# DLRM tower: deferring the hi/lo split of the dot products, moving the weight loads to the sync queue and the W1 split into the first pair

A Trainium2 kernel in raw Bass, reviewed for correctness before it was run.

## The reference

~~~python
import numpy as np
import jax
import jax.numpy as jnp
def _softmax(x, axis=-1):
    return jax.nn.softmax(x, axis=axis)
def _gelu(x):
    return jax.nn.gelu(x, approximate=True)
def _silu(x):
    return jax.nn.silu(x)
def _sigmoid(x):
    return jax.nn.sigmoid(x)
def _layernorm(x, axis=-1, eps=1e-05):
    m = jnp.mean(x, axis=axis, keepdims=True)
    v = jnp.var(x, axis=axis, keepdims=True)
    return (x - m) / jnp.sqrt(v + eps)
def _scatter_add(tgt, idx, src, axis=0):
    return tgt.at[idx].add(src)
def _segment_sum(src, seg, n):
    return jax.ops.segment_sum(src, seg, n)
kernel_name = 'mk_dlrm_tower_d1_rec_r8_ec299b'
def setup_inputs(seed: int=0):
    np.random.seed(seed)
    _w = jnp.asarray
    def _rec_inputs():
        import jax
        import jax.numpy as jnp
        _tk = jax.random.key(seed)
        ids = jnp.stack([jax.random.randint(jax.random.fold_in(_tk, 200 + f), (2048,), 0, v, jnp.int32) for f, v in enumerate([1250, 1250, 1250, 12500, 12500, 12500, 1000, 12500, 125000, 1000, 1000, 1250, 1000, 1250, 1000, 1000, 1000, 12500, 1000, 1250, 1250, 12500, 12500, 12500, 1000, 1000])], axis=1)
        tbl_0 = 0.05 * jax.random.normal(jax.random.fold_in(_tk, 500 + 0), (1250, 128), jnp.float32)
        tbl_1 = 0.05 * jax.random.normal(jax.random.fold_in(_tk, 500 + 1), (1250, 128), jnp.float32)
        tbl_2 = 0.05 * jax.random.normal(jax.random.fold_in(_tk, 500 + 2), (1250, 128), jnp.float32)
        tbl_3 = 0.05 * jax.random.normal(jax.random.fold_in(_tk, 500 + 3), (12500, 128), jnp.float32)
        tbl_4 = 0.05 * jax.random.normal(jax.random.fold_in(_tk, 500 + 4), (12500, 128), jnp.float32)
        tbl_5 = 0.05 * jax.random.normal(jax.random.fold_in(_tk, 500 + 5), (12500, 128), jnp.float32)
        tbl_6 = 0.05 * jax.random.normal(jax.random.fold_in(_tk, 500 + 6), (1000, 128), jnp.float32)
        tbl_7 = 0.05 * jax.random.normal(jax.random.fold_in(_tk, 500 + 7), (12500, 128), jnp.float32)
        tbl_8 = 0.05 * jax.random.normal(jax.random.fold_in(_tk, 500 + 8), (125000, 128), jnp.float32)
        tbl_9 = 0.05 * jax.random.normal(jax.random.fold_in(_tk, 500 + 9), (1000, 128), jnp.float32)
        tbl_10 = 0.05 * jax.random.normal(jax.random.fold_in(_tk, 500 + 10), (1000, 128), jnp.float32)
        tbl_11 = 0.05 * jax.random.normal(jax.random.fold_in(_tk, 500 + 11), (1250, 128), jnp.float32)
        tbl_12 = 0.05 * jax.random.normal(jax.random.fold_in(_tk, 500 + 12), (1000, 128), jnp.float32)
        tbl_13 = 0.05 * jax.random.normal(jax.random.fold_in(_tk, 500 + 13), (1250, 128), jnp.float32)
        tbl_14 = 0.05 * jax.random.normal(jax.random.fold_in(_tk, 500 + 14), (1000, 128), jnp.float32)
        tbl_15 = 0.05 * jax.random.normal(jax.random.fold_in(_tk, 500 + 15), (1000, 128), jnp.float32)
        tbl_16 = 0.05 * jax.random.normal(jax.random.fold_in(_tk, 500 + 16), (1000, 128), jnp.float32)
        tbl_17 = 0.05 * jax.random.normal(jax.random.fold_in(_tk, 500 + 17), (12500, 128), jnp.float32)
        tbl_18 = 0.05 * jax.random.normal(jax.random.fold_in(_tk, 500 + 18), (1000, 128), jnp.float32)
        tbl_19 = 0.05 * jax.random.normal(jax.random.fold_in(_tk, 500 + 19), (1250, 128), jnp.float32)
        tbl_20 = 0.05 * jax.random.normal(jax.random.fold_in(_tk, 500 + 20), (1250, 128), jnp.float32)
        tbl_21 = 0.05 * jax.random.normal(jax.random.fold_in(_tk, 500 + 21), (12500, 128), jnp.float32)
        tbl_22 = 0.05 * jax.random.normal(jax.random.fold_in(_tk, 500 + 22), (12500, 128), jnp.float32)
        tbl_23 = 0.05 * jax.random.normal(jax.random.fold_in(_tk, 500 + 23), (12500, 128), jnp.float32)
        tbl_24 = 0.05 * jax.random.normal(jax.random.fold_in(_tk, 500 + 24), (1000, 128), jnp.float32)
        tbl_25 = 0.05 * jax.random.normal(jax.random.fold_in(_tk, 500 + 25), (1000, 128), jnp.float32)
        _rk = jax.random.fold_in(_tk, 7)
        r_dense_features = -0.000520686 + 1.00062 * jax.random.normal(jax.random.fold_in(_rk, 101), (2048, 128), jnp.float32)
        W_top1 = 0.0405887 * jax.random.normal(jax.random.fold_in(_tk, 801), (607, 512), jnp.float32)
        W_top2 = 0.0441942 * jax.random.normal(jax.random.fold_in(_tk, 802), (512, 256), jnp.float32)
        W_top3 = 0.0625 * jax.random.normal(jax.random.fold_in(_tk, 803), (256, 1), jnp.float32)
        b_top1 = jnp.zeros((512,), jnp.float32)
        b_top2 = jnp.zeros((256,), jnp.float32)
        return (r_dense_features, ids, tbl_0, tbl_1, tbl_2, tbl_3, tbl_4, tbl_5, tbl_6, tbl_7, tbl_8, tbl_9, tbl_10, tbl_11, tbl_12, tbl_13, tbl_14, tbl_15, tbl_16, tbl_17, tbl_18, tbl_19, tbl_20, tbl_21, tbl_22, tbl_23, tbl_24, tbl_25, W_top1, b_top1, W_top2, b_top2, W_top3)
    r_dense_features, ids, tbl_0, tbl_1, tbl_2, tbl_3, tbl_4, tbl_5, tbl_6, tbl_7, tbl_8, tbl_9, tbl_10, tbl_11, tbl_12, tbl_13, tbl_14, tbl_15, tbl_16, tbl_17, tbl_18, tbl_19, tbl_20, tbl_21, tbl_22, tbl_23, tbl_24, tbl_25, W_top1, b_top1, W_top2, b_top2, W_top3 = _rec_inputs()
    def _L0_rec_setup():
        import jax, jax.numpy as jnp
        import numpy as np
        B, F, D = (2048, 26, 128)
        key = jax.random.key(seed)
        k1, k2 = jax.random.split(key)
        dense_features = jax.random.normal(k1, (B, D), dtype=jnp.float32)
        sparse_values = jax.random.normal(k2, (B, F, D), dtype=jnp.float32)
        return {'dense_features': dense_features, 'sparse_values': sparse_values}
    _L0_rec_all = _L0_rec_setup()
    _L0_rec_in = {k: v for k, v in _L0_rec_all.items() if k in ()}
    del _L0_rec_all
    return {'r_dense_features': r_dense_features, 'ids': ids, 'tbl_0': tbl_0, 'tbl_1': tbl_1, 'tbl_2': tbl_2, 'tbl_3': tbl_3, 'tbl_4': tbl_4, 'tbl_5': tbl_5, 'tbl_6': tbl_6, 'tbl_7': tbl_7, 'tbl_8': tbl_8, 'tbl_9': tbl_9, 'tbl_10': tbl_10, 'tbl_11': tbl_11, 'tbl_12': tbl_12, 'tbl_13': tbl_13, 'tbl_14': tbl_14, 'tbl_15': tbl_15, 'tbl_16': tbl_16, 'tbl_17': tbl_17, 'tbl_18': tbl_18, 'tbl_19': tbl_19, 'tbl_20': tbl_20, 'tbl_21': tbl_21, 'tbl_22': tbl_22, 'tbl_23': tbl_23, 'tbl_24': tbl_24, 'tbl_25': tbl_25, 'W_top1': W_top1, 'b_top1': b_top1, 'W_top2': W_top2, 'b_top2': b_top2, 'W_top3': W_top3}
def reference(r_dense_features, ids, tbl_0, tbl_1, tbl_2, tbl_3, tbl_4, tbl_5, tbl_6, tbl_7, tbl_8, tbl_9, tbl_10, tbl_11, tbl_12, tbl_13, tbl_14, tbl_15, tbl_16, tbl_17, tbl_18, tbl_19, tbl_20, tbl_21, tbl_22, tbl_23, tbl_24, tbl_25, W_top1, b_top1, W_top2, b_top2, W_top3):
    import jax
    import jax.numpy as jnp
    def _L0_rec_ref(dense_features, sparse_values):
        import jax, jax.numpy as jnp
        import numpy as np
        B, F, D = (2048, 26, 128)
        sd = jnp.einsum('bfd,bd->bf', sparse_values, dense_features)
        ss = jnp.einsum('bfd,bgd->bfg', sparse_values, sparse_values)
        iu, ju = jnp.triu_indices(F, k=1)
        pairs = ss[:, iu, ju]
        return jnp.concatenate([dense_features, sd, pairs], axis=1)
    e = jnp.stack([tbl_0[ids[:, 0]], tbl_1[ids[:, 1]], tbl_2[ids[:, 2]], tbl_3[ids[:, 3]], tbl_4[ids[:, 4]], tbl_5[ids[:, 5]], tbl_6[ids[:, 6]], tbl_7[ids[:, 7]], tbl_8[ids[:, 8]], tbl_9[ids[:, 9]], tbl_10[ids[:, 10]], tbl_11[ids[:, 11]], tbl_12[ids[:, 12]], tbl_13[ids[:, 13]], tbl_14[ids[:, 14]], tbl_15[ids[:, 15]], tbl_16[ids[:, 16]], tbl_17[ids[:, 17]], tbl_18[ids[:, 18]], tbl_19[ids[:, 19]], tbl_20[ids[:, 20]], tbl_21[ids[:, 21]], tbl_22[ids[:, 22]], tbl_23[ids[:, 23]], tbl_24[ids[:, 24]], tbl_25[ids[:, 25]]], axis=1)
    z = _L0_rec_ref(r_dense_features, e)
    z = z.reshape(z.shape[0], -1)
    h = jnp.concatenate([z, r_dense_features], axis=1)
    h = jnp.maximum(h @ W_top1 + b_top1, 0.0)
    h = jnp.maximum(h @ W_top2 + b_top2, 0.0)
    y = h @ W_top3
    return y
_drawn_inputs = setup_inputs
def setup_inputs(seed=0):
    import zlib
    import numpy as np
    out = dict(_drawn_inputs(seed))
    spreads = {'b_top1': (0.0, 0.1), 'b_top2': (0.0, 0.1)}
    factors = {}
    for name, (base, spread) in spreads.items():
        noise = np.random.default_rng([zlib.crc32(name.encode()), seed]).standard_normal(out[name].shape)
        drawn = base * np.exp(spread * noise) if base else spread * noise
        out[name] = jnp.asarray(drawn.astype(out[name].dtype))
    for name, factor in factors.items():
        out[name] = (out[name] * factor).astype(out[name].dtype)
    return out
~~~

## The kernel before

This version passed the check below.

~~~python
from contextlib import ExitStack
import numpy as np
import concourse.bass as bass
from concourse import mybir
P = 128
QUAD = 32
TILES = 2
CHUNK = 4
GROUP = 4
GROUPS_PER_UNIT = 16
ROWS_AT_MOST = 1024
SLOTS = 4
ON_CHIP = (14, 15, 16, 24, 25)
DMA = 16
CHUNK_VECTORS = [[0, 1, 2, 3], [4, 5, 6, 7], [8, 9, 10, 11], [17, 18, 19, 20], [21, 22, 23], [12, 13, 26]]
DOT_BLOCKS = {0: (0, 1), 1: (2, 3)}
STEPS = [("transpose 0", 0), ("transpose 0", 1), ("look up", 0), ("look up", 1), ("layer 1", 0), ("transpose 0", 2),
         ("look up", 2), ("layer 1", 1), ("transpose 0", 3), ("look up", 3), ("transpose 0", 4), ("look up", 4),
         ("transpose 0", 5), ("layer 1", 2), ("gram", 0), ("layer 1", 3),
         ("transpose 1", 0), ("transpose 1", 1), ("gram", 1), ("transpose 1", 2), ("transpose 1", 3), ("layer 2", 0),
         ("transpose 1", 4), ("transpose 1", 5), ("layer 2", 1), ("gram", 2), ("layer 3", 0), ("gram", 3)]
BUILD_AHEAD = {("transpose 1", 4): 0, ("layer 3", 0): 1}
def runs_of(vectors):
    runs = []
    for n, v in enumerate(vectors):
        if runs and v == runs[-1][0] + runs[-1][1]:
            runs[-1][1] += 1
        else:
            runs.append([v, 1, n])
    return runs
def dlrm_tower(nc, table, dense, ids, ids_t, W1, b1, W2, b2, W3, out):
    fp32, fp32r, int32 = mybir.dt.float32, mybir.dt.float32r, mybir.dt.int32
    ALU, ACT = mybir.AluOpType, mybir.ActivationFunctionType
    B, F = ids.shape
    D = dense.shape[1]
    N1, N2 = W2.shape
    V = F + 1
    KT = -(-F // 4)
    last_rows = (F - 4 * (KT - 1)) * QUAD
    NS = P * TILES
    PAIRS = B // NS
    UNITS = P // (GROUP * GROUPS_PER_UNIT)
    C1, C2 = N1 // P, N2 // P
    first_pair_row = D + F
    last_dense_row = first_pair_row + F * (F - 1) // 2
    WEIGHT_DMAS = 6 + (F - 1) + 4
    gathered = [f for f in range(F) if f not in ON_CHIP]
    sources = gathered + [F]
    G, X = len(gathered), len(ON_CHIP)
    TR = table[ON_CHIP[0]].shape[0]
    M = ROWS_AT_MOST // P
    TP = TR // M
    assert all(table[f].shape[0] == TR for f in ON_CHIP) and TP * M == TR
    CHUNKS = len(CHUNK_VECTORS)
    assert sorted(sum(CHUNK_VECTORS, [])) == sources
    fills = [step for step in STEPS if step[0] in ("look up", "transpose 0", "transpose 1")]
    FILLS = len(fills)
    assert FILLS == X + 2 * CHUNKS
    def fill_no(p, kind, n):
        at = p * FILLS + fills.index((kind, n))
        return at % 2, at // 2
    def last_fill(p, h, b):
        kinds = (f"transpose {h}", "look up")
        return max(fill_no(p, *fill)[1] for fill in fills if fill[0] in kinds and fill_no(p, *fill)[0] == b)
    with ExitStack() as ctx:
        def sb(name, shape, dt=fp32):
            return ctx.enter_context(nc.sbuf_tensor(name, shape, dt))
        def sem(name):
            return ctx.enter_context(nc.semaphore(name))
        ids_sb = sb("ids_sb", [P, SLOTS, F], int32)
        rows = sb("rows", [P, SLOTS, G, D])
        dense_rows = sb("dense_rows", [P, TILES, D])
        ids_wide = sb("ids_wide", [TP, X, NS], int32)
        row_id = sb("row_id", [TP, M], int32)
        onehot = sb("onehot", [TP, 2, M, NS], fp32r)
        table_hi = sb("table_hi", [TP, X, M, D], fp32r)
        table_lo = sb("table_lo", [TP, X, M, D], fp32r)
        vecs = sb("vecs", [D, NS, QUAD])
        dots = sb("dots", [P, KT + 1, NS])
        dots_hi = sb("dots_hi", [P, KT + 1, NS], fp32r)
        dots_lo = sb("dots_lo", [P, KT + 1, NS], fp32r)
        h1 = sb("h1", [P, C1, NS])
        h2 = sb("h2", [P, C2, NS])
        y = sb("y", [QUAD + 1, PAIRS // 2, NS])
        w1_hi = sb("w1_hi", [P, KT + 1, N1], fp32r)
        w1_lo = sb("w1_lo", [P, KT + 1, N1], fp32r)
        w2 = sb("w2", [P, C1, N2])
        w3 = sb("w3", [P, C2])
        bias1 = sb("bias1", [P, C1])
        bias2 = sb("bias2", [P, C2])
        ident = sb("ident", [P, P])
        staging = [dots[0:TP].rearrange("p k s -> p (k s)")[:, s * M * D:(s + 1) * M * D] for s in range(2)]
        w1 = rows[:, 2:4].rearrange("p s g d -> p (s g d)")[:, 0:(KT + 2) * N1].rearrange("p (k n) -> p k n", n=N1)
        fill_ps = [ctx.enter_context(nc.psum_tensor(f"fill_ps{b}", [P, CHUNK, P], fp32)) for b in range(2)]
        gram_ps = ctx.enter_context(nc.psum_tensor("gram_ps", [P, GROUPS_PER_UNIT, P], fp32))
        mlp_ps = [ctx.enter_context(nc.psum_tensor(f"mlp_ps{b}", [P, 2, NS], fp32)) for b in range(2)]
        looked_up = [fill_ps[b][:].rearrange("d v s -> d (v s)")[:, 0:NS] for b in range(2)]
        ids_landed = [sem(f"ids_landed{s}") for s in range(SLOTS)]
        dense_landed = [sem(f"dense_landed{h}") for h in range(TILES)]
        rows_landed = [sem(f"rows_landed{s}") for s in range(SLOTS)]
        gathers_begun = sem("gathers_begun")
        ids_wide_landed = sem("ids_wide_landed")
        table_landed = [sem(f"table_landed{s}") for s in range(2)]
        table_hi_ready = sem("table_hi_ready")
        table_lo_ready = sem("table_lo_ready")
        weights_landed = sem("weights_landed")
        w1_zeroed = sem("w1_zeroed")
        w1_summed = sem("w1_summed")
        w1_hi_ready = sem("w1_hi_ready")
        w1_lo_ready = sem("w1_lo_ready")
        ident_zeroed = sem("ident_zeroed")
        ident_ready = sem("ident_ready")
        row_id_ready = sem("row_id_ready")
        pads_zeroed = sem("pads_zeroed")
        onehot_ready = sem("onehot_ready")
        filled = [sem(f"filled{b}") for b in range(2)]
        moved = [sem(f"moved{b}") for b in range(2)]
        gram_ready = sem("gram_ready")
        dots_moved = [sem(f"dots_moved{e}") for e in range(2)]
        split_hi = sem("split_hi")
        split_lo = sem("split_lo")
        dots_padded = sem("dots_padded")
        layer1_ready = sem("layer1_ready")
        h1_ready = sem("h1_ready")
        layer2_ready = sem("layer2_ready")
        h2_ready = sem("h2_ready")
        y_ps_ready = sem("y_ps_ready")
        y_moved = sem("y_moved")
        out_written = sem("out_written")
        ids_of = ids.rearrange("(q s p) f -> q s p f", s=SLOTS, p=P)
        dense_of = dense.rearrange("(i h p) d -> i h p d", h=TILES, p=P)
        def run_pairs(engine, pair):
            pair(0, 0, first=True)
            with engine.Fori(0, PAIRS // 2 - 1) as q:
                pair(q, 1)
                pair(q + 1, 0)
            pair(PAIRS // 2 - 1, 1, last=True)
        def before(q, p):
            return (q, 0) if p else (q - 1, 1)
        def after(q, p):
            return (q + 1, 0) if p else (q, 1)
        def move_fill(copy, b, kind, n):
            if kind == "look up":
                return copy(vecs[:, :, ON_CHIP[n]], looked_up[b])
            h = int(kind[-1])
            for f, m, at in runs_of(CHUNK_VECTORS[n]):
                last = copy(vecs[:, h * P:(h + 1) * P, f:f + m].rearrange("d s v -> d v s"), fill_ps[b][:, at:at + m, :])
                if f + m == V:
                    last = copy(dots[:, KT, h * P:(h + 1) * P], fill_ps[b][:, at + m - 1, :])
            return last
        def move_dots(copy, blocks, h, u):
            at = h * P + u * GROUP * GROUPS_PER_UNIT
            for s in blocks:
                for r in range(4):
                    n = len(range(r, F, 4))
                    last = copy(
                        dots[r * QUAD:(r + 1) * QUAD, 0:n, at + s:at + GROUP * GROUPS_PER_UNIT:GROUP]
                        .rearrange("f k g -> f g k"),
                        gram_ps[s * QUAD:(s + 1) * QUAD, :, s * F + r:(s + 1) * F:4])
            return last
        block = ctx.enter_context(nc.Block())
        @block.sync
        def _(sp):
            for s in range(SLOTS):
                sp.dma_start(ids_sb[:, s, :], ids_of[0, s]).then_inc(ids_landed[s], DMA)
                if s < TILES:
                    sp.dma_start(dense_rows[:, s, :], dense_of[0, s]).then_inc(dense_landed[s], DMA)
                if s < 2:
                    sp.dma_start(staging[s], table[ON_CHIP[s]].rearrange("(p m) d -> p (m d)", m=M)).then_inc(table_landed[s], DMA)
            sp.dma_start(ids_wide[:], ids_t[:, 0:NS].partition_broadcast(TP)).then_inc(ids_wide_landed, DMA)
            for x in range(2, X):
                sp.wait_ge(table_lo_ready, x - 1)
                sp.dma_start(staging[x % 2], table[ON_CHIP[x]].rearrange("(p m) d -> p (m d)", m=M)).then_inc(table_landed[x % 2], DMA)
            def load_pair(i, p, q_of_slots):
                if q_of_slots is not None:
                    for s in (2 * p, 2 * p + 1):
                        sp.wait_ge(rows_landed[s], q_of_slots * (G * DMA))
                        sp.dma_start(ids_sb[:, s, :], ids_of[bass.ds(q_of_slots, 1), s].rearrange("o p f -> (o p) f")).then_inc(ids_landed[s], DMA)
                sp.wait_ge(onehot_ready, i * X)
                cols = ids_t[:, i * NS:(i + 1) * NS] if isinstance(i, int) else ids_t[:, bass.ds(i * NS, NS)]
                sp.dma_start(ids_wide[:], cols.partition_broadcast(TP)).then_inc(ids_wide_landed, DMA)
                for h in range(TILES):
                    (q, pp) = (0, 0) if isinstance(i, int) else before(q_of_slots, p)
                    b, no = fill_no(pp, f"transpose {h}", CHUNKS - 1)
                    sp.wait_ge(filled[b], q * FILLS + (no + 1))
                    tile = dense_of[i, h] if isinstance(i, int) else dense_of[bass.ds(i, 1), h].rearrange("o p d -> (o p) d")
                    sp.dma_start(dense_rows[:, h, :], tile).then_inc(dense_landed[h], DMA)
            load_pair(1, 1, None)
            with sp.Fori(1, PAIRS // 2) as q:
                for p in range(2):
                    load_pair(2 * q + p, p, q)
            sp.wait_ge(y_moved, PAIRS)
            out_of = out.rearrange("(q p s) o -> p (o q) s", p=2, s=NS)
            for p in range(2):
                sp.dma_start(out_of[p:p + 1], y[p * QUAD:p * QUAD + 1]).then_inc(out_written, DMA)
            sp.wait_ge(out_written, 2 * DMA)
        @block.gpsimd
        def _(pool):
            nc.gpsimd.memset(ident[:], 0.0).then_inc(ident_zeroed, 1)
            pool.wait_ge(ident_zeroed, 1)
            nc.gpsimd.affine_select(out=ident[:], in_=ident[:], compare_op=ALU.not_equal, fill=1.0,
                                    base=0, pattern=[[-1, P]], channel_multiplier=1).then_inc(ident_ready, 1)
            nc.gpsimd.iota(row_id[:], pattern=[[1, M]], base=0, channel_multiplier=M).then_inc(row_id_ready, 1)
            def gather(s):
                for n, f in enumerate(gathered):
                    nc.gpsimd.indirect_dma_start(
                        out=rows[:, s, n, :], out_offset=None, in_=table[f],
                        in_offset=bass.IndirectOffsetOnAxis(ap=ids_sb[:, s, f:f + 1], axis=0),
                    ).then_inc(rows_landed[s], DMA)
            for s in range(SLOTS):
                if s == 2:
                    pool.wait_ge(w1_lo_ready, 1)
                pool.wait_ge(ids_landed[s], DMA)
                gather(s)
            with pool.Fori(1, PAIRS // 2) as q:
                for s in range(SLOTS):
                    pool.wait_ge(ids_landed[s], (q + 1) * DMA)
                    b, no = fill_no(s // 2, f"transpose {s % 2}", CHUNKS - 1)
                    pool.wait_ge(filled[b], (q - 1) * FILLS + (no + 1))
                    pool.sem_inc(gathers_begun, 1)
                    gather(s)
        @block.scalar
        def _(act):
            def copy(out_ap, in_ap):
                return nc.scalar.activation(out_ap, in_ap, ACT.Copy)
            def relu1(q, p, b):
                act.wait_ge(layer1_ready, (2 * q + p) * 2 + (b + 1))
                for c in (2 * b, 2 * b + 1):
                    last = nc.scalar.activation(h1[:, c, :], mlp_ps[b][:, c % 2, :], ACT.Relu, bias=bias1[:, c:c + 1])
                last.then_inc(h1_ready, 1)
            def relu2(q, p):
                act.wait_ge(layer2_ready, 2 * q + (p + 1))
                for m in range(C2):
                    last = nc.scalar.activation(h2[:, m, :], mlp_ps[m][:, 0, :], ACT.Relu, bias=bias2[:, m:m + 1])
                last.then_inc(h2_ready, 1)
            def split(q, p, h):
                for e in range(2):
                    act.wait_ge(dots_moved[e], (2 * q + p) * (TILES * UNITS) + ((h + 1) * UNITS))
                tile = slice(h * P, (h + 1) * P)
                copy(dots_hi[:, :, tile], dots[:, :, tile]).then_inc(split_hi, 1)
            def pair(q, p, first=False, last=False):
                for kind, n in STEPS:
                    if (kind, n) in fills:
                        b, no = fill_no(p, kind, n)
                        if b == 1:
                            act.wait_ge(filled[1], q * FILLS + (no + 1))
                            move_fill(copy, 1, kind, n).then_inc(moved[1], 1)
                    elif kind == "gram":
                        act.wait_ge(gram_ready, (2 * q + p) * (TILES * UNITS) + (n + 1))
                        move_dots(copy, DOT_BLOCKS[1], n // UNITS, n % UNITS).then_inc(dots_moved[1], 1)
                        if n % UNITS == UNITS - 1:
                            split(q, p, n // UNITS)
                    elif kind == "layer 1" and n % 2 and not first:
                        relu1(*before(q, p), n // 2)
                    elif (kind, n) == ("layer 2", C2 - 1) and not first:
                        relu2(*before(q, p))
            act.dma_start(w1[:, KT, :], W1[0:D, :]).then_inc(weights_landed, DMA)
            act.dma_start(w1[:, KT + 1, :], W1[last_dense_row:last_dense_row + D, :]).then_inc(weights_landed, DMA)
            act.dma_start(w2[:], W2.rearrange("(c p) n -> p c n", p=P)).then_inc(weights_landed, DMA)
            act.dma_start(w3[:], W3.rearrange("(c p) o -> p (c o)", p=P), allow_slow_non_contiguous=True).then_inc(weights_landed, DMA)
            act.dma_start(bias1[:], b1.rearrange("(c p) -> p c", p=P), allow_slow_non_contiguous=True).then_inc(weights_landed, DMA)
            act.dma_start(bias2[:], b2.rearrange("(c p) -> p c", p=P), allow_slow_non_contiguous=True).then_inc(weights_landed, DMA)
            act.wait_ge(w1_zeroed, 1)
            row = first_pair_row
            for g in range(F - 1):
                at, n = (g % 4) * QUAD, F - 1 - g
                act.dma_start(w1[at + g + 1:at + F, g // 4, :], W1[row:row + n, :]).then_inc(weights_landed, DMA)
                row += n
            for r in range(4):
                at, n = r * QUAD + F, len(range(r, F, 4))
                act.dma_start(w1[at:at + 1, 0:n, :],
                              W1[D + r:D + F:4, :].rearrange("(o k) n -> o k n", o=1)).then_inc(weights_landed, DMA)
            for x in range(X):
                act.wait_ge(table_landed[x % 2], (x // 2 + 1) * DMA)
                copy(table_hi[:, x].rearrange("p m d -> p (m d)"), staging[x % 2]).then_inc(table_hi_ready, 1)
            act.wait_ge(w1_summed, 1)
            copy(w1_hi[:], w1[:, 0:KT + 1, :]).then_inc(w1_hi_ready, 1)
            act.wait_ge(weights_landed, WEIGHT_DMAS * DMA)
            run_pairs(act, pair)
            for b in range(2):
                relu1(PAIRS // 2 - 1, 1, b)
            relu2(PAIRS // 2 - 1, 1)
        @block.vector
        def _(dve):
            def build_onehot(q, p, x):
                if x >= 2:
                    b, no = fill_no(p, "look up", x - 2)
                    dve.wait_ge(filled[b], q * FILLS + (no + 1))
                nc.vector.tensor_tensor(
                    onehot[:, x % 2], ids_wide[:, x, :].unsqueeze(1).to_broadcast([TP, M, NS]),
                    row_id[:].unsqueeze(2).to_broadcast([TP, M, NS]), ALU.is_equal).then_inc(onehot_ready, 1)
            def move_y(q, p):
                dve.wait_ge(y_ps_ready, 2 * q + (p + 1))
                to = y[p * QUAD:p * QUAD + 1, q, :] if isinstance(q, int) else \
                    y[p * QUAD:p * QUAD + 1, bass.ds(q, 1), :].rearrange("o q s -> o (q s)")
                nc.vector.tensor_scalar(to, mlp_ps[1][0:1, 1, :], 1.0, None, ALU.mult).then_inc(y_moved, 1)
            def split(q, p, h):
                dve.wait_ge(split_hi, (2 * q + p) * TILES + (h + 1))
                tile = slice(h * P, (h + 1) * P)
                nc.vector.tensor_tensor(dots_lo[:, :, tile], dots[:, :, tile], dots_hi[:, :, tile].bitcast(fp32),
                                        ALU.subtract).then_inc(split_lo, 1)
            def pair(q, p, first=False, last=False):
                for kind, n in STEPS:
                    if (kind, n) in fills:
                        b, no = fill_no(p, kind, n)
                        if b == 0:
                            dve.wait_ge(filled[0], q * FILLS + (no + 1))
                            move_fill(nc.vector.tensor_copy, 0, kind, n).then_inc(moved[0], 1)
                    elif kind == "gram":
                        dve.wait_ge(gram_ready, (2 * q + p) * (TILES * UNITS) + (n + 1))
                        move_dots(nc.vector.tensor_copy, DOT_BLOCKS[0], n // UNITS, n % UNITS).then_inc(dots_moved[0], 1)
                        if n % UNITS == UNITS - 1:
                            split(q, p, n // UNITS)
                    elif kind == "layer 3" and not first:
                        move_y(*before(q, p))
                    if kind == "look up" and n + 2 < X:
                        build_onehot(q, p, n + 2)
                    if (kind, n) in BUILD_AHEAD and not last:
                        if BUILD_AHEAD[kind, n] == 0:
                            dve.wait_ge(ids_wide_landed, (2 * q + (p + 2)) * DMA)
                        build_onehot(*after(q, p), BUILD_AHEAD[kind, n])
            nc.vector.memset(w1[:, 0:KT, :], 0.0).then_inc(w1_zeroed, 1)
            nc.vector.memset(vecs[:, :, V:QUAD], 0.0).then_inc(pads_zeroed, 1)
            for x in range(X):
                dve.wait_ge(table_hi_ready, x + 1)
                nc.vector.tensor_tensor(table_lo[:, x].rearrange("p m d -> p (m d)"), staging[x % 2],
                                        table_hi[:, x].rearrange("p m d -> p (m d)").bitcast(fp32),
                                        ALU.subtract).then_inc(table_lo_ready, 1)
            dve.wait_ge(table_lo_ready, X)
            nc.vector.memset(dots[last_rows:P, KT - 1, :], 0.0).then_inc(dots_padded, 1)
            dve.wait_ge(weights_landed, WEIGHT_DMAS * DMA)
            nc.vector.tensor_tensor(w1[:, KT, :], w1[:, KT, :], w1[:, KT + 1, :], ALU.add).then_inc(w1_summed, 1)
            dve.wait_ge(w1_hi_ready, 1)
            nc.vector.tensor_tensor(w1_lo[:], w1[:, 0:KT + 1, :], w1_hi[:].bitcast(fp32), ALU.subtract).then_inc(w1_lo_ready, 1)
            dve.wait_ge(row_id_ready, 1)
            dve.wait_ge(ids_wide_landed, DMA)
            for x in range(2):
                build_onehot(0, 0, x)
            run_pairs(dve, pair)
            move_y(PAIRS // 2 - 1, 1)
        @block.tensor
        def _(pe):
            def wait_bank(q, p, b, no):
                if not (isinstance(q, int) and q == 0 and no == 0):
                    pe.wait_ge(moved[b], q * FILLS + no)
            def look_up(q, p, x, first):
                b, no = fill_no(p, "look up", x)
                if first:
                    pe.wait_ge(table_lo_ready, x + 1)
                pe.wait_ge(onehot_ready, (2 * q + p) * X + (x + 1))
                wait_bank(q, p, b, no)
                for m in range(M):
                    for part in (table_hi, table_lo):
                        last = nc.tensor.matmul(looked_up[b], part[:, x, m, :], onehot[:, x % 2, m, :],
                                                start=(m == 0 and part is table_hi), stop=(m == M - 1 and part is table_lo))
                last.then_inc(filled[b], 1)
            def transpose(q, p, h, n):
                b, no = fill_no(p, f"transpose {h}", n)
                s = 2 * p + h
                if n == 0:
                    pe.wait_ge(rows_landed[s], (q + 1) * (G * DMA))
                    pe.wait_ge(dense_landed[h], (2 * q + (p + 1)) * DMA)
                wait_bank(q, p, b, no)
                for at, v in enumerate(CHUNK_VECTORS[n]):
                    source = dense_rows[:, h, :] if v == F else rows[:, s, gathered.index(v), :]
                    last = nc.tensor.transpose(fill_ps[b][:, at, :], source, ident[:])
                last.then_inc(filled[b], 1)
            def gram(q, p, n, first):
                h, u = n // UNITS, n % UNITS
                if u == 0:
                    for b in range(2):
                        pe.wait_ge(moved[b], q * FILLS + (last_fill(p, h, b) + 1))
                if not (first and n == 0):
                    for e in range(2):
                        pe.wait_ge(dots_moved[e], (2 * q + p) * (TILES * UNITS) + n)
                for g in range(GROUPS_PER_UNIT):
                    at = h * P + (u * GROUPS_PER_UNIT + g) * GROUP
                    last = nc.tensor.matmul(gram_ps[:, g, 0:GROUP * F].rearrange("p (s g) -> p s g", s=GROUP),
                                            vecs[:, at:at + GROUP, :].rearrange("d s v -> d (s v)"),
                                            vecs[:, at:at + GROUP, 0:F], start=True, stop=True)
                last.then_inc(gram_ready, 1)
            def layer1(q, p, c):
                if c == 0:
                    pe.wait_ge(split_lo, (2 * q + (p + 1)) * TILES)
                to, cols = mlp_ps[c // 2][:, c % 2, :], slice(c * P, (c + 1) * P)
                for k in range(KT + 1):
                    for turn, (a, b) in enumerate(((w1_hi, dots_hi), (w1_hi, dots_lo), (w1_lo, dots_hi))):
                        last = nc.tensor.matmul(to, a[:, k, cols], b[:, k, :], start=(k == turn == 0), stop=(k == KT and turn == 2))
                if c % 2:
                    last.then_inc(layer1_ready, 1)
            def layer2(q, p, m):
                if m == 0:
                    pe.wait_ge(h1_ready, (2 * q + p) * 2 + 2)
                for c in range(C1):
                    last = nc.tensor.matmul(mlp_ps[m][:, 0, :], w2[:, c, m * P:(m + 1) * P], h1[:, c, :],
                                            start=(c == 0), stop=(c == C1 - 1))
                if m == C2 - 1:
                    last.then_inc(layer2_ready, 1)
            def layer3(q, p):
                pe.wait_ge(h2_ready, 2 * q + (p + 1))
                for m in range(C2):
                    last = nc.tensor.matmul(mlp_ps[1][0:1, 1, :], w3[:, m:m + 1], h2[:, m, :],
                                            start=(m == 0), stop=(m == C2 - 1))
                last.then_inc(y_ps_ready, 1)
            def pair(q, p, first=False, last=False):
                for kind, n in STEPS:
                    if kind == "look up":
                        look_up(q, p, n, first)
                    elif kind in ("transpose 0", "transpose 1"):
                        transpose(q, p, int(kind[-1]), n)
                    elif kind == "gram":
                        gram(q, p, n, first)
                    elif kind == "layer 1" and not first:
                        layer1(*before(q, p), n)
                    elif kind == "layer 2" and not first:
                        layer2(*before(q, p), n)
                    elif kind == "layer 3" and not first:
                        layer3(*before(q, p))
            pe.wait_ge(ident_ready, 1)
            pe.wait_ge(pads_zeroed, 1)
            pe.wait_ge(dots_padded, 1)
            run_pairs(pe, pair)
            pe.wait_ge(y_moved, PAIRS - 1)
            for c in range(C1):
                layer1(PAIRS // 2 - 1, 1, c)
            for m in range(C2):
                layer2(PAIRS // 2 - 1, 1, m)
            layer3(PAIRS // 2 - 1, 1)
def kernel(**inputs):
    import concourse.bacc as bacc
    from concourse.bass_utils import run_bass_kernel_spmd
    nc = bacc.Bacc("TRN2", target_bir_lowering=False, num_devices=1)
    inputs["ids_t"] = np.asarray(inputs["ids"]).T[list(ON_CHIP)]
    arrays, aps = {}, {}
    for name, a in inputs.items():
        a = np.ascontiguousarray(a)
        arrays[f"in_{name}"] = a
        aps[name] = nc.dram_tensor(f"in_{name}", a.shape, mybir.dt.from_np(a.dtype), kind="ExternalInput").ap()
    B, F = inputs["ids"].shape
    out = nc.dram_tensor("out_y", (B, 1), mybir.dt.float32, kind="ExternalOutput").ap()
    dlrm_tower(nc, [aps[f"tbl_{f}"] for f in range(F)], aps["r_dense_features"], aps["ids"], aps["ids_t"],
               aps["W_top1"], aps["b_top1"], aps["W_top2"], aps["b_top2"], aps["W_top3"], out)
    return run_bass_kernel_spmd(nc, [arrays], core_ids=[0]).results[0]["out_y"]
~~~

## The change

The change shortens start-up and takes the hi/lo splits off the critical path. The 35 weight DMAs are issued from the sync engine. The W1 sum and its hi/lo split move from the prologue into the first pair, after its first-half transposes. The split of the dot products becomes its own step: half 0 runs later in the same pair, half 1 early in the next pair, just before layer 1 needs it, and the one-hot build-ahead moves back by one step.

~~~diff
--- before.py
+++ after.py
@@ -13,14 +13,15 @@
 ON_CHIP = (14, 15, 16, 24, 25)
 DMA = 16
 CHUNK_VECTORS = [[0, 1, 2, 3], [4, 5, 6, 7], [8, 9, 10, 11], [17, 18, 19, 20], [21, 22, 23], [12, 13, 26]]
 DOT_BLOCKS = {0: (0, 1), 1: (2, 3)}
-STEPS = [("transpose 0", 0), ("transpose 0", 1), ("look up", 0), ("look up", 1), ("layer 1", 0), ("transpose 0", 2),
+STEPS = [("transpose 0", 0), ("transpose 0", 1), ("split", 1), ("look up", 0), ("look up", 1), ("layer 1", 0), ("transpose 0", 2),
          ("look up", 2), ("layer 1", 1), ("transpose 0", 3), ("look up", 3), ("transpose 0", 4), ("look up", 4),
          ("transpose 0", 5), ("layer 1", 2), ("gram", 0), ("layer 1", 3),
-         ("transpose 1", 0), ("transpose 1", 1), ("gram", 1), ("transpose 1", 2), ("transpose 1", 3), ("layer 2", 0),
+         ("transpose 1", 0), ("transpose 1", 1), ("gram", 1), ("transpose 1", 2), ("transpose 1", 3), ("layer 2", 0), ("split", 0),
          ("transpose 1", 4), ("transpose 1", 5), ("layer 2", 1), ("gram", 2), ("layer 3", 0), ("gram", 3)]
-BUILD_AHEAD = {("transpose 1", 4): 0, ("layer 3", 0): 1}
+SPLIT_WEIGHTS_AFTER = ("transpose 0", 5)
+BUILD_AHEAD = {("transpose 1", 5): 0, ("layer 3", 0): 1}
 def runs_of(vectors):
     runs = []
     for n, v in enumerate(vectors):
         if runs and v == runs[-1][0] + runs[-1][1]:
@@ -170,8 +171,24 @@
             sp.dma_start(ids_wide[:], ids_t[:, 0:NS].partition_broadcast(TP)).then_inc(ids_wide_landed, DMA)
             for x in range(2, X):
                 sp.wait_ge(table_lo_ready, x - 1)
                 sp.dma_start(staging[x % 2], table[ON_CHIP[x]].rearrange("(p m) d -> p (m d)", m=M)).then_inc(table_landed[x % 2], DMA)
+            sp.dma_start(w1[:, KT, :], W1[0:D, :]).then_inc(weights_landed, DMA)
+            sp.dma_start(w1[:, KT + 1, :], W1[last_dense_row:last_dense_row + D, :]).then_inc(weights_landed, DMA)
+            sp.dma_start(w2[:], W2.rearrange("(c p) n -> p c n", p=P)).then_inc(weights_landed, DMA)
+            sp.dma_start(w3[:], W3.rearrange("(c p) o -> p (c o)", p=P), allow_slow_non_contiguous=True).then_inc(weights_landed, DMA)
+            sp.dma_start(bias1[:], b1.rearrange("(c p) -> p c", p=P), allow_slow_non_contiguous=True).then_inc(weights_landed, DMA)
+            sp.dma_start(bias2[:], b2.rearrange("(c p) -> p c", p=P), allow_slow_non_contiguous=True).then_inc(weights_landed, DMA)
+            sp.wait_ge(w1_zeroed, 1)
+            row = first_pair_row
+            for g in range(F - 1):
+                at, n = (g % 4) * QUAD, F - 1 - g
+                sp.dma_start(w1[at + g + 1:at + F, g // 4, :], W1[row:row + n, :]).then_inc(weights_landed, DMA)
+                row += n
+            for r in range(4):
+                at, n = r * QUAD + F, len(range(r, F, 4))
+                sp.dma_start(w1[at:at + 1, 0:n, :],
+                              W1[D + r:D + F:4, :].rearrange("(o k) n -> o k n", o=1)).then_inc(weights_landed, DMA)
             def load_pair(i, p, q_of_slots):
                 if q_of_slots is not None:
                     for s in (2 * p, 2 * p + 1):
                         sp.wait_ge(rows_landed[s], q_of_slots * (G * DMA))
@@ -247,37 +264,24 @@
                             move_fill(copy, 1, kind, n).then_inc(moved[1], 1)
                     elif kind == "gram":
                         act.wait_ge(gram_ready, (2 * q + p) * (TILES * UNITS) + (n + 1))
                         move_dots(copy, DOT_BLOCKS[1], n // UNITS, n % UNITS).then_inc(dots_moved[1], 1)
-                        if n % UNITS == UNITS - 1:
-                            split(q, p, n // UNITS)
+                    elif (kind, n) == ("split", 0):
+                        split(q, p, 0)
+                    elif (kind, n) == ("split", 1) and not first:
+                        split(*before(q, p), 1)
                     elif kind == "layer 1" and n % 2 and not first:
                         relu1(*before(q, p), n // 2)
                     elif (kind, n) == ("layer 2", C2 - 1) and not first:
                         relu2(*before(q, p))
-            act.dma_start(w1[:, KT, :], W1[0:D, :]).then_inc(weights_landed, DMA)
-            act.dma_start(w1[:, KT + 1, :], W1[last_dense_row:last_dense_row + D, :]).then_inc(weights_landed, DMA)
-            act.dma_start(w2[:], W2.rearrange("(c p) n -> p c n", p=P)).then_inc(weights_landed, DMA)
-            act.dma_start(w3[:], W3.rearrange("(c p) o -> p (c o)", p=P), allow_slow_non_contiguous=True).then_inc(weights_landed, DMA)
-            act.dma_start(bias1[:], b1.rearrange("(c p) -> p c", p=P), allow_slow_non_contiguous=True).then_inc(weights_landed, DMA)
-            act.dma_start(bias2[:], b2.rearrange("(c p) -> p c", p=P), allow_slow_non_contiguous=True).then_inc(weights_landed, DMA)
-            act.wait_ge(w1_zeroed, 1)
-            row = first_pair_row
-            for g in range(F - 1):
-                at, n = (g % 4) * QUAD, F - 1 - g
-                act.dma_start(w1[at + g + 1:at + F, g // 4, :], W1[row:row + n, :]).then_inc(weights_landed, DMA)
-                row += n
-            for r in range(4):
-                at, n = r * QUAD + F, len(range(r, F, 4))
-                act.dma_start(w1[at:at + 1, 0:n, :],
-                              W1[D + r:D + F:4, :].rearrange("(o k) n -> o k n", o=1)).then_inc(weights_landed, DMA)
+                    if first and (kind, n) == SPLIT_WEIGHTS_AFTER:
+                        act.wait_ge(w1_summed, 1)
+                        copy(w1_hi[:], w1[:, 0:KT + 1, :]).then_inc(w1_hi_ready, 1)
             for x in range(X):
                 act.wait_ge(table_landed[x % 2], (x // 2 + 1) * DMA)
                 copy(table_hi[:, x].rearrange("p m d -> p (m d)"), staging[x % 2]).then_inc(table_hi_ready, 1)
-            act.wait_ge(w1_summed, 1)
-            copy(w1_hi[:], w1[:, 0:KT + 1, :]).then_inc(w1_hi_ready, 1)
-            act.wait_ge(weights_landed, WEIGHT_DMAS * DMA)
             run_pairs(act, pair)
+            split(PAIRS // 2 - 1, 1, 1)
             for b in range(2):
                 relu1(PAIRS // 2 - 1, 1, b)
             relu2(PAIRS // 2 - 1, 1)
         @block.vector
@@ -308,14 +312,22 @@
                             move_fill(nc.vector.tensor_copy, 0, kind, n).then_inc(moved[0], 1)
                     elif kind == "gram":
                         dve.wait_ge(gram_ready, (2 * q + p) * (TILES * UNITS) + (n + 1))
                         move_dots(nc.vector.tensor_copy, DOT_BLOCKS[0], n // UNITS, n % UNITS).then_inc(dots_moved[0], 1)
-                        if n % UNITS == UNITS - 1:
-                            split(q, p, n // UNITS)
+                    elif (kind, n) == ("split", 0):
+                        split(q, p, 0)
+                    elif (kind, n) == ("split", 1) and not first:
+                        split(*before(q, p), 1)
                     elif kind == "layer 3" and not first:
                         move_y(*before(q, p))
                     if kind == "look up" and n + 2 < X:
                         build_onehot(q, p, n + 2)
+                    if first and (kind, n) == SPLIT_WEIGHTS_AFTER:
+                        dve.wait_ge(weights_landed, WEIGHT_DMAS * DMA)
+                        nc.vector.tensor_tensor(w1[:, KT, :], w1[:, KT, :], w1[:, KT + 1, :], ALU.add).then_inc(w1_summed, 1)
+                        dve.wait_ge(w1_hi_ready, 1)
+                        nc.vector.tensor_tensor(w1_lo[:], w1[:, 0:KT + 1, :], w1_hi[:].bitcast(fp32),
+                                                ALU.subtract).then_inc(w1_lo_ready, 1)
                     if (kind, n) in BUILD_AHEAD and not last:
                         if BUILD_AHEAD[kind, n] == 0:
                             dve.wait_ge(ids_wide_landed, (2 * q + (p + 2)) * DMA)
                         build_onehot(*after(q, p), BUILD_AHEAD[kind, n])
@@ -327,17 +339,14 @@
                                         table_hi[:, x].rearrange("p m d -> p (m d)").bitcast(fp32),
                                         ALU.subtract).then_inc(table_lo_ready, 1)
             dve.wait_ge(table_lo_ready, X)
             nc.vector.memset(dots[last_rows:P, KT - 1, :], 0.0).then_inc(dots_padded, 1)
-            dve.wait_ge(weights_landed, WEIGHT_DMAS * DMA)
-            nc.vector.tensor_tensor(w1[:, KT, :], w1[:, KT, :], w1[:, KT + 1, :], ALU.add).then_inc(w1_summed, 1)
-            dve.wait_ge(w1_hi_ready, 1)
-            nc.vector.tensor_tensor(w1_lo[:], w1[:, 0:KT + 1, :], w1_hi[:].bitcast(fp32), ALU.subtract).then_inc(w1_lo_ready, 1)
             dve.wait_ge(row_id_ready, 1)
             dve.wait_ge(ids_wide_landed, DMA)
             for x in range(2):
                 build_onehot(0, 0, x)
             run_pairs(dve, pair)
+            split(PAIRS // 2 - 1, 1, 1)
             move_y(PAIRS // 2 - 1, 1)
         @block.tensor
         def _(pe):
             def wait_bank(q, p, b, no):
~~~

## The check

The check is the build for the chip, then a run in the instruction-level simulator with its race detector on. The run must end, and the outputs must be finite and agree with the reference within bounds. The ways it can end:

A. it passes
B. a data race: two accesses to the same memory (SBUF, PSUM or DRAM) that nothing orders, a PSUM bank conflict among them
C. a semaphore race: a wait that different increments can meet, or an increment or clear that is not ordered with a wait and can change what the wait sees
D. deadlock or hang: instructions wait on each other for ever, whether the build finds the cycle, the simulator stops, or the run times out
E. NaN or inf turns up in an output or on the way
F. wrong values: finite, but they differ from the reference by more than the check allows
G. a read of memory that was never written or still holds another tile's data, or an access out of bounds
H. the build refuses the kernel: no space, an operand or instruction that the hardware rules do not allow, or a check of the builder such as low-precision accumulation
I. the chip stops the program with an error

## The review, before the run

Sizes: PAIRS = 8, UNITS = 2, FILLS = 17, G = 21, X = 5, KT = 7, WEIGHT_DMAS = 35. The new "split" steps are not in `fills`, so every `fill_no` value is unchanged.

**dots, reuse after the later split.** Half 1 of pair i is now split after ("transpose 0", 1) of pair i+1.
- The next writers of that half are ("transpose 1", 5), grams 2 and 3 of pair i+1.
- The next writers of half 0 are ("transpose 0", 5), grams 0 and 1.
- Chunk 5 of "transpose 0" is fill 10 (DVE) for p=0 and fill 27 (ACT) for p=1, so ACT can overwrite a row that DVE's subtract reads.
- PE orders this. `layer1` at c == 0 waits `split_lo, (2 * q + (p + 1)) * TILES`, and it precedes all these fills and grams in PE order. Their `filled` and `gram_ready` increments therefore follow both splits of pair i.

**dots_hi / dots_lo against layer 1.** Split 0 waits for both `dots_moved` at base + 2, so gram 1 has finished on PE. Gram 1 follows ("layer 1", 3), the last reader of the previous pair's halves. Split 1 waits for base + 4, which is later still. DVE writes `dots_lo` only after `split_hi`.

**Split counts.** Half 0 runs 8 times. Half 1 runs 7 times in the pairs (skipped when `first`) and once after `run_pairs`. That gives 16 on `split_hi` and on `split_lo`, and the final layer 1 waits for 16. The order is h0, h1, h0, h1, as the wait formulas assume.

**mlp_ps.** Layer 1 of the next pair overwrites what `relu2` and `move_y` read. DVE reaches split 1 after `move_y`, and ACT reaches it after `relu2`, so `split_lo` still covers both.

**Weights.** SP issues 6 + 25 + 4 = 35 DMAs, and DVE waits for 35 * 16 = 560.
- ACT lost its own `weights_landed` wait but reads `bias1` and `bias2`. It now waits `w1_summed` in the first pair, which DVE increments after the 560 wait. The first relu is in the second pair.
- PE reads `w1_hi`, `w1_lo`, `w2` and `w3` behind `split_lo` and `h1_ready`, both later than the W1 split on DVE and ACT.
- The zeroed rows are still guarded by `sp.wait_ge(w1_zeroed, 1)`.

**w1 aliases rows slots 2 and 3.** It takes 9 * 512 = 4608 of 5376 elements. Pool holds these gathers on `w1_lo_ready`, which follows the reads of w1. Pair (0, 0) uses only slots 0 and 1, so it can reach the W1 split without them.

**Deadlock, the least trusted place.** In the first pair DVE waits for weights, ACT waits for `w1_summed`, and DVE then waits for `w1_hi_ready`.
- DVE arrives after fill 10. PE needs `moved[0]` = 5 for that, which DVE gave at fill 8.
- ACT arrives after fill 9, lookup 4, whose one-hot was built at lookup 2.
- SP's weight DMAs need only `table_lo_ready` 3 and `w1_zeroed`, both from DVE's prologue. The sequence is a handshake without a cycle.
- At the new steps, ACT waits for earlier gram moves, then DVE waits for ACT. PE waits at layer 1, which is later.

**Build-ahead.** At ("transpose 1", 5) DVE waits for the next `ids_wide`. SP issues it after `onehot_ready` reaches (i+1) * 5 and before that load's dense waits, so it can arrive. DVE's last `filled[0]` wait is ("transpose 1", 5) for p=0 and ("transpose 1", 4) for p=1, both after lookup 4. Onehot slot 0 is therefore free.

**Lost prologue ordering.** ACT enters the pairs earlier. Its first `vecs` and `dots` writes still follow PE, which waited for `pads_zeroed` and `dots_padded`. The latter follows the last staging read.

**Uninitialised reads, build, numerics.** Split 1 of pair 0 is skipped in the first pair, so no unwritten dots are read. Operands, dtypes and shapes are the ones that passed. Loop expressions through `before(q, p)` were already used by `relu1`. No arithmetic changes.

Chances: A 90%, B 4%, C 1%, D 2%, E 0.5%, F 1%, G 0.5%, H 1%, I 0%.
Forecast: A

## The result

The version passed the check.

## Which parts matter

Each of these was run through the same check:

- the change without its part at lines 174 to 252 (from `def load_pair(i, p, q_of_slots):`) of the kernel before: deadlocked ("DeadlockException: Deadlock detected! / simulate(): machine quiescent with 29 timeline(s) still parked — deadlock: /   core 0 I-1145: parked on SemWait { wait: SyncWait { sync_type: semaphore, id: 116, ant_name: Some("weights_landed"), wait_mode: sem_ge_imm, wait_value: Some(560), wait_reg: None }, receive_overhead_ns: 7 }")
- the change without its part at lines 257 to 272 (from `act.dma_start(w1[:, KT, :], W1[0:D, :]).then_inc(weights_landed, DMA)`) of the kernel before: failed with a data race ("RaceCondition: Single-core race (core 0) / WRITE(rows) without proper synchronization with prior op WRITE(rows) that updates weights_landed to 16, but this WRITE only waited on weights_landed >= 0. Both are SDMA packets (numbered per (queue, engine) ring, over the whole run, in the order their producers registered them): prior is packets on HWDGE queue of Activation (qActDynamicHW) engines 0,1,2,3,4,5,6,7,8,9,10,11,12,13,14,15 (#0 on engine 0); current is packets on HWDGE queue of SP (qSPDynamicHW) engines 0,1,2,3,4,5,6,7,8,9,10,11,12,13,14,15 (#12 on en")
- the change without its part at lines 318 to 318 (from `if (kind, n) in BUILD_AHEAD and not last:`) of the kernel before: deadlocked ("DeadlockException: Deadlock detected! / simulate(): machine quiescent with 64 timeline(s) still parked — deadlock: /   core 0 I-108: parked on SemWait { wait: SyncWait { sync_type: semaphore, id: 126, ant_name: Some("filled0"), wait_mode: sem_ge_imm, wait_value: Some(9), wait_reg: None }, receive_overhead_ns: 0 }")

## Why

**Later split against reuse of `dots`.** Half 1 of a pair is now read by ACT and DVE inside the next pair.
- The next writers of `dots` on ACT and DVE follow `filled` or `gram_ready` increments from ("transpose 0", 5), ("gram", 0) and later steps.
- On PE all of those come after ("layer 1", 0). That step opens with `pe.wait_ge(split_lo, (2 * q + (p + 1)) * TILES)`, so one wait protects both halves.
- In STEPS, ("split", 1) stands before ("layer 1", 0), where PE parks. Put after ("transpose 0", 2) instead, the engine that moves fill 4 (ACT when p = 1, as in pair (0, 1), where this split first runs; DVE when p = 0) would wait for that fill before its side of the split, while PE issues it only after layer 1, and the kernel would deadlock (not run).

**`dots_hi` and `dots_lo`.** Their last reader is ("layer 1", 3). Split 0 waits for `dots_moved` of gram 1, and gram 1 follows that step on PE.

**Counts.** Half 0 is split 8 times. Half 1 is split 7 times in the pairs and once after `run_pairs`. The last layer 1 waits for (2 * 3 + 2) * 2 = 16. Without the trailing `split(PAIRS // 2 - 1, 1, 1)` the count would stop at 15 (not run).

**Weight loads on SP.** 6 + 25 + 4 = 35 DMAs give the 560 that DVE waits for. Two runs show that adding them to SP and removing them from ACT belong together.
- Without lines 174 to 252 neither engine issues them. The tool reports a wait on `weights_landed` for 560 that never ends. That part also holds ACT's new split steps, so the run says nothing separate about those.
- Without lines 257 to 272 both engines issue them. The tool reports a race between an Activation-queue write and an SP-queue write of `rows`, the tensor that `w1` aliases.

**W1 split inside the first pair.** After ("transpose 0", 5), DVE sums and signals `w1_summed`, ACT copies and signals `w1_hi_ready`, and DVE subtracts and signals `w1_lo_ready`. Leaving out DVE's part at line 318 deadlocked. The order in the code gives the chain:
- ACT parks on `act.wait_ge(w1_summed, 1)`, before its ("gram", 0) move.
- PE runs gram 0 and two more fills, then parks at gram 1 on `dots_moved[1]` of 1, which that ACT move would have given.
- DVE moves gram 0 and ("transpose 1", 1), then parks on `gram_ready` of 2.
- Fill 16, ("transpose 1", 5), is therefore never made. It is the ninth fill of bank 0.

The printed wait, `filled0` for 9, fits SP's `load_pair(1, 1, None)` at h = 1. DVE stops before its own wait for that value, and Pool stops earlier on `w1_lo_ready`. The tool text does not name the engine.

**`w1` on rows slots 2 and 3.** Pool holds those gathers behind `pool.wait_ge(w1_lo_ready, 1)`, and pair (0, 0) transposes only slots 0 and 1. Done after ("transpose 0", 5) of pair (0, 1), the split would wait for fills that need slot 2, while slot 2 waited for the split (not run).

**ACT's dropped `weights_landed` wait.** `bias1` and `bias2` are first read in the second pair. ACT waits for `w1_summed` in the first, and DVE signals it after the 560 wait.

**One-hot slot 0.** Its last reader is look up 4, and PE issues ("transpose 1", 4) after that. DVE has waited for that fill or the one after it before it builds ahead.

**Not settled.** No run moved the split steps or the build-ahead step alone, so their margins rest on the code. Whether the change saves time is not shown.

## On a chip

The simulator pass shows neither a time saved nor a result from a chip. DVE and ACT still read the same `gram_ps` banks together, in quadrants 0 and 1 against 2 and 3; the Trainium skill's PSUM page measured accesses to different quadrants of one bank as clean on trn2, but this kernel has no chip run shown.

## The review in hindsight

The forecast was right. The step that decided it was following the later `dots` reads to their next writers, finding that ACT may overwrite what DVE reads, and then placing PE's `split_lo` wait ahead of every such fill and gram. Counting 16 increments against the final wait and walking the W1 handshake in each engine's order closed the hang. The first-pair handshake, named the least trusted place, is where, by the code, both of the deadlocks among the left-out-part runs begin.

One argument is thinner than the rest. The build-ahead was closed with "before that load's dense waits, so it can arrive". SP runs in order, so the preceding load's dense waits and this load's `rows_landed` waits also stand in front of the `ids_wide` DMA. They concern fills of the pair before the one in progress and rows already transposed, so the conclusion stands, but that step was not written out.

## What to carry to other kernels

When a consumer is moved into the next trip, list the next writers of what it reads on every engine, and find for each of them the wait that it sits behind. Check that the moved step also comes before the point where another engine parks for it.
When DMAs move between engines, the adding and the removing belong together: here, with neither engine issuing them the count was never reached, and with both issuing them the writes raced.
A handshake moved from a prologue into a loop step needs all its sides at a point each engine can reach; leaving one side out surfaced here as a stuck wait on an unrelated semaphore.
